# A change to a kernel

A Trainium2 kernel in raw Bass. Each change is traced through the code before it is run; then its result is given, and at the end why.

## The inputs

From the reference program:

~~~python
kernel_name = 'mk_macaron_d1_jaxref_r8_82bf64'
_drawn_inputs = setup_inputs
def setup_inputs(seed: int=0):
    np.random.seed(seed)
    _w = jnp.asarray
    def _L0_attn_setup():
        import jax, jax.numpy as jnp
        import numpy as np
        GAMMA = 0.96875
        H = 128
        B = 4
        L = 256
        key = jax.random.key(seed)
        k0, k1, k2, k3, k4 = jax.random.split(key, 5)
        x = jax.random.normal(k0, (B, L, H), dtype=jnp.float32)
        weight_q = jax.random.normal(k1, (H, H), dtype=jnp.float32) / H
        weight_k = jax.random.normal(k2, (H, H), dtype=jnp.float32) / H
        weight_v = jax.random.normal(k3, (H, H), dtype=jnp.float32) / H
        theta = jax.random.normal(k4, (H,), dtype=jnp.float32) / H
        return {'x': x, 'weight_q': weight_q, 'weight_k': weight_k, 'weight_v': weight_v, 'theta': theta}
    _L0_attn_in = _L0_attn_setup()
    def _L0_ffn_setup():
        import jax, jax.numpy as jnp
        import numpy as np
        B, S, D, H, E, F, K = (2, 128, 128, 16, 8, 512, 2)
        EPS = 1e-05
        def _layernorm(x, g, b):
            mu = jnp.mean(x, axis=-1, keepdims=True)
            var = jnp.mean(jnp.square(x - mu), axis=-1, keepdims=True)
            return (x - mu) * jax.lax.rsqrt(var + EPS) * g + b
        key = jax.random.key(seed)
        ks = jax.random.split(key, 12)
        w = lambda k, shape: jax.random.normal(k, shape, dtype=jnp.float32) * 0.02
        return {'x': jax.random.normal(ks[0], (B, S, D), dtype=jnp.float32), 'ln1_g': jnp.ones((D,), jnp.float32), 'ln1_b': jnp.zeros((D,), jnp.float32), 'ln2_g': jnp.ones((D,), jnp.float32), 'ln2_b': jnp.zeros((D,), jnp.float32), 'Wq': w(ks[1], (D, D)), 'Wk': w(ks[2], (D, D)), 'Wv': w(ks[3], (D, D)), 'Wo': w(ks[4], (D, D)), 'Wg': w(ks[5], (D, E)), 'W1': w(ks[6], (E, D, F)), 'b1': jnp.zeros((E, F), jnp.float32), 'W2': w(ks[7], (E, F, D)), 'b2': jnp.zeros((E, D), jnp.float32)}
    _L0_ffn_in = _L0_ffn_setup()
    _d = {'L0_attn_x': _L0_attn_in['x'], 'L0_attn_weight_q': _L0_attn_in['weight_q'], 'L0_attn_weight_k': _L0_attn_in['weight_k'], 'L0_attn_weight_v': _L0_attn_in['weight_v'], 'L0_attn_theta': _L0_attn_in['theta'], 'L0_ffn_ln1_g': _L0_ffn_in['ln1_g'], 'L0_ffn_ln1_b': _L0_ffn_in['ln1_b'], 'L0_ffn_ln2_g': _L0_ffn_in['ln2_g'], 'L0_ffn_ln2_b': _L0_ffn_in['ln2_b'], 'L0_ffn_Wq': _L0_ffn_in['Wq'], 'L0_ffn_Wk': _L0_ffn_in['Wk'], 'L0_ffn_Wv': _L0_ffn_in['Wv'], 'L0_ffn_Wo': _L0_ffn_in['Wo'], 'L0_ffn_Wg': _L0_ffn_in['Wg'], 'L0_ffn_W1': _L0_ffn_in['W1'], 'L0_ffn_b1': _L0_ffn_in['b1'], 'L0_ffn_W2': _L0_ffn_in['W2'], 'L0_ffn_b2': _L0_ffn_in['b2']}
    _x0 = _d['L0_attn_x']
    _d['L0_attn_x'] = jax.random.normal(jax.random.fold_in(jax.random.key(seed), 1), (4, 1024, 128), dtype=_x0.dtype)
    del _x0
    return _d
def setup_inputs(seed=0):
    import zlib
    import numpy as np
    out = dict(_drawn_inputs(seed))
    spreads = {'L0_ffn_ln1_g': (1.0, 0.6),
     'L0_ffn_ln1_b': (0.0, 0.8),
     'L0_ffn_ln2_g': (1.0, 0.6),
     'L0_ffn_ln2_b': (0.0, 0.737),
     'L0_ffn_b1': (0.0, 0.799),
     'L0_ffn_b2': (0.0, 0.444)}
    factors = {'L0_ffn_Wq': 8.0, 'L0_ffn_Wk': 8.0, 'L0_ffn_Wv': 8.0, 'L0_ffn_Wo': 8.0, 'L0_ffn_W1': 3.011}
    for name, (base, spread) in spreads.items():
        noise = np.random.default_rng([zlib.crc32(name.encode()), seed]).standard_normal(out[name].shape)
        drawn = base * np.exp(spread * noise) if base else spread * noise
        out[name] = jnp.asarray(drawn.astype(out[name].dtype))
    for name, factor in factors.items():
        out[name] = (out[name] * factor).astype(out[name].dtype)
    return out
~~~

## The kernel

This version passes the check below. Parts that the changes do not touch are left out, as marked.

~~~python
from contextlib import ExitStack
import concourse.bass as bass
from concourse import mybir
ALU = mybir.AluOpType
ACT = mybir.ActivationFunctionType
F32 = mybir.dt.float32
F32R = mybir.dt.float32r
BF16 = mybir.dt.bfloat16
AX = mybir.AxisListType
P = 128
D = 128
BATCH, SEQ = 4, 1024
TOK = BATCH * SEQ
# ... lines 14 to 16 left out
GH = 4
GROUPS = BATCH * HEADS // GH
KT = SEQ // P
ROWS = 64
# ... lines 21 to 106 left out
def macaron(nc, x_in, small_in, w, out):
    with ExitStack() as ctx:
        def sb(name, shape, dt=F32):
            return ctx.enter_context(nc.sbuf_tensor(name, shape, dt))
        def sem(name):
            return ctx.enter_context(nc.semaphore(name))
        x = sb("x", [P, TILES * D])
        qkv = sb("qkv", [P, 3 * TILES * D])
        cx = qkv[:, 0:TILES * D]
        wp = [sb(f"wp{i}", [P, W_COLS], F32R) for i in range(2)]
        w1p = [half[:, 0:EXPERTS * FF] for half in wp]
        w2p = [half[:, EXPERTS * FF:W_COLS] for half in wp]
        w_piece = sb("w_piece", [P, W_PIECE])
        small = sb("small", [P, sum(w for _, w in SMALL)])
        at = dict(zip([name for name, _ in SMALL], [sum(w for _, w in SMALL[:i]) for i in range(len(SMALL))]))
        part = {name: small[:, at[name]:at[name] + w] for name, w in SMALL}
        wqkv_sb, wo_sb, wg_sb, rw_sb, b2_sb, tab = (part[n] for n in ("wqkv", "wo", "wg", "rw", "b2", "table"))
        b1_sb = part["b1"].rearrange("p (e f) -> p e f", e=EXPERTS)
        cols = part["cols"]
        ident_b = sb("ident_b", [P, P], BF16)
        st = sb("st", [P, TILES * 6])
        mean = sb("mean", [P, TILES])
        var = sb("var", [P, TILES])
        rstd = sb("rstd", [P, TILES])
        rstd2 = sb("rstd2", [P, TILES])
        shift = sb("shift", [P, TILES])
        sd = sb("sd", [P, TILES])
        ta = sb("ta", [P, TILES])
        tb = sb("tb", [P, TILES])
        gate = sb("gate", [P, 8, 32])
        gs = sb("gs", [P, 8, 4])
        st2 = sb("st2", [P, 4, 6])
        mv2 = sb("mv2", [P, 4, 2])
        ln2c = sb("ln2c", [P, 4, 4])
        wts_t = sb("wts_t", [32, P])[:, :]
        state = sb("state", [P, BATCH * D])
        with ExitStack() as phase:
            def at_(name, shape, dt=F32):
                return phase.enter_context(nc.sbuf_tensor(name, shape, dt))
            pbuf = at_("pbuf", [P, 2, GH, 512])
            q0 = [at_(f"q0{i}", [P, 2, 512], BF16) for i in range(2)]
            qm = [at_(f"qm{i}", [P, 2, 512], BF16) for i in range(2)]
            ct = at_("ct", [P, 512])
            rest = at_("rest", [P, 2, KT * GH * DH])
            nmax = at_("nmax", [P, 2, 2, 16])
            negm = at_("negm", [P, 16])
            negr = at_("negr", [P, 16])
            rden = at_("rden", [P, 16])
            qst, vst, kpad = [None] * 2, [None] * 2, [None] * 2
# ... lines 156 to 162 stand in the diff
                return phase.enter_context(nc.sbuf_tensor(name, shape, dt))[:, :]
            hr = [at_(f"hr{i}", [P, 512]) for i in range(4)]
            hp = [[at_(f"hp{part}{i}", [P, 512], F32R) for i in range(8)] for part in range(2)]
            tmp = [at_(f"tmp{i}", [P, 512]) for i in range(2)]
            acc, *mtp_odd = (at_("acc", [P, 512]), at_("mtp01", [P, 512], F32R), at_("mtp11", [P, 512], F32R))
            mtp = [[at_(f"mtp{part}0", [P, 512], F32R), mtp_odd[part]] for part in range(2)]
            cbuf, cxt, x2, zn2, mtf = (at_(n, [P, 512]) for n in ("cbuf", "cxt", "x2", "zn2", "mtf"))
        with ExitStack() as phase:
            def at_(name, shape, dt=F32):
                return phase.enter_context(nc.sbuf_tensor(name, shape, dt))[:, :]
            zn = [at_(f"zn{i}", [P, 512]) for i in range(2)]
            ht = [at_(f"ht{i}", [P, 512]) for i in range(2)]
            rzt, rq, rk, rqd, rv, rkd = ([at_(f"{n}{i}", [P, 512]) for i in range(2)]
                                         for n in ("rzt", "rq", "rk", "rqd", "rv", "rkd"))
            ram = at_("ram", [P, 512])
        wbc = [qkv[:, 4096 * (i + 1):4096 * (i + 2)] for i in range(2)]
        w_dram = nc.dram_tensor("w_scratch", [2, 32, P], F32, kind="Internal").ap()
        ps = ctx.enter_context(nc.psum_tensor("ps", [P, 8, 512], F32))
        ident = tab[:, C_IDENT:C_IDENT + P]
        qkv5 = qkv[:, :].rearrange("p (a h n) -> p a h n", a=3, h=4)
        x_loaded = [sem(f"x_loaded{i}") for i in range(X_LOADS)]
        small_loaded, w_loaded, w_split, w_rest = (
            sem("small_loaded"), sem("w_loaded"), sem("w_split"), sem("w_rest"))
        consts_done, theta_z, theta_e = sem("consts_done"), sem("theta_z"), sem("theta_e")
        stats_done, var_ready, sd_ready, norm_ready = (sem("stats_done"), sem("var_ready"),
                                                       sem("sd_ready"), sem("norm_ready"))
        dve_seq, pool_seq = sem("dve_seq"), sem("pool_seq")
        zn_ready, zn_turned, ht_ready, qkv_done, qkv_stored = (
            sem("zn_ready"), sem("zn_turned"), sem("ht_ready"), sem("qkv_done"), sem("qkv_stored"))
        stacks_clear = sem("stacks_clear")
        kst_ready, qst_ready, vst_ready = sem("kst_ready"), sem("qst_ready"), sem("vst_ready")
        turned, turn_taken = sem("turned"), sem("turn_taken")
        max_filled, max_taken = sem("max_filled"), sem("max_taken")
        neg_ready = sem("neg_ready")
        s_filled, exp_done, pv_done, ct_ready = sem("s_filled"), sem("exp_done"), sem("pv_done"), sem("ct_ready")
        cbuf_ready, cx_turned, cxt_ready, wo_done, x2_ready, var2_ready, sd2_ready, norm2_ready = (
            sem("cbuf_ready"), sem("cx_turned"), sem("cxt_ready"), sem("wo_done"), sem("x2_ready"),
            sem("var2_ready"), sem("sd2_ready"), sem("norm2_ready"))
        zn2_ready, zn2_turned, mt_ready, logits_done, lm_ready, ex_ready, w_ready, w_turned, wt_ready = (
            sem("zn2_ready"), sem("zn2_turned"), sem("mt_ready"), sem("logits_done"), sem("lm_ready"),
            sem("ex_ready"), sem("w_ready"), sem("w_turned"), sem("wt_ready"))
        w_written, w_spread = sem("w_written"), sem("w_spread")
        mtf_ready, down_done, hh_ready, hl_even, hl_odd = (sem("mtf_ready"), sem("down_done"), sem("hh_ready"),
                                                           sem("hl_even"), sem("hl_odd"))
        h_filled, gelu_done, tmp_ready, tmp_added, out_turned, x_final = (
            sem("h_filled"), sem("gelu_done"), sem("tmp_ready"), sem("tmp_added"), sem("out_turned"),
            sem("x_final"))
        rz_ready, rz_turned, rzt_ready, rq_done, rk_done, rkv_done, rq_ready, rk_ready = (
            sem("rz_ready"), sem("rz_turned"), sem("rzt_ready"), sem("rq_done"), sem("rk_done"),
# ... lines 212 to 217 left out
        def group_view(a, g):
            return qkv[:, bass.ds(g * 256 + a * TILES * D, 256)].rearrange(
                "p (t h d) -> p t h d", t=KT, h=GH)
        def parts(eng, chain, room, a, g, dst, order):
            src = group_view(a, g)
            r = [room[:, i, :].rearrange("p (t h d) -> p t h d", t=KT, h=GH) for i in range(2)]
            def rows(j):
                return dst[:, :, :, 8 * j:8 * j + 8]
            level = [[j for j, part in enumerate(order) if part == n] for n in range(3)]
            for j in level[0][1:]:
                eng.tensor_copy(rows(j), src)
            chain.link(eng.tensor_copy(rows(level[0][0]), src))
            chain.link(eng.tensor_tensor(r[0], src, rows(level[0][0]), ALU.subtract))
            for j in level[1][1:]:
                eng.tensor_copy(rows(j), r[0])
            chain.link(eng.tensor_copy(rows(level[1][0]), r[0]))
            chain.link(eng.tensor_tensor(r[1], r[0], rows(level[1][0]), ALU.subtract))
            return eng.tensor_copy(rows(level[2][0]), r[1])
        @block.sync
        def _(sp):
            width = TILES * D // X_LOADS
            for i in range(X_LOADS):
                cut = slice(i * width, (i + 1) * width)
                sp.dma_start(x[:, cut], x_in[:, cut]).then_inc(x_loaded[i], 16)
            sp.dma_start(small[:, :], small_in).then_inc(small_loaded, 16)
            sp.dma_start(w_piece[:, :], w[:, 0:W_PIECE]).then_inc(w_loaded, 16)
            with sp.Fori(1, W_PIECES) as i:
                sp.wait_ge(w_rest, i)
                sp.dma_start(w_piece[:, :], w[:, bass.ds(i * W_PIECE, W_PIECE)]).then_inc(w_loaded, 16)
            def spread(layer, c, par):
                n = layer * CHUNKS + c
                sp.wait_ge(wt_ready, n + 1)
                sp.dma_start(w_dram[par], wts_t).then_inc(w_written, 16)
                sp.wait_ge(w_written, n * 16 + 16)
                if not (isinstance(c, int) and layer == 0 and c < 2):
                    sp.wait_ge(tmp_ready, n * 8 - 8)
                sp.dma_start(wbc[par], w_dram[par].rearrange("r t -> (r t)").partition_broadcast(P)
                             ).then_inc(w_spread, 16)
            def store(c):
                sp.wait_ge(x_final, CHUNKS + c + 1)
                cut = bass.ds(c * 512, 512)
                sp.dma_start(out[:, cut], x[:, cut]).then_inc(stored, 16)
            for layer in range(2):
                spread(layer, 0, 0)
                spread(layer, 1, 1)
                with sp.Fori(1, 4) as i:
                    for u in range(2):
                        if layer == 1:
                            store(i * 2 + (u - 2))
                        spread(layer, i * 2 + u, u)
            store(6)
            store(7)
            sp.wait_ge(stored, 16 * CHUNKS)
        @block.gpsimd
        def _(pool):
            def apart():
                pool.nop(nofuse=True)
# ... lines 275 to 281 stand in the diff
                pool.memset(kst[:, :, :, MAX_ROW:MAX_ROW + 3], 1.0)
                for i in range(2):
                    last = pool.memset(vst[i][:, :, :, DH:DH + 1], 1.0)
                chain.link(last)
                pool.nop(nofuse=True).then_inc(stacks_clear, 1)
            def body(layer, g, par, n):
                at = dict((name, i) for i, (name, _) in enumerate(turns(n)))
                before = turns_before(g) + layer * TURNS_OF_LAYER
                G = g + layer * GROUPS
                if 0 <= n + 1 < GROUPS:
                    if n >= 1 or layer:
                        pool.wait_ge(ct_ready, G * 2)
                        apart()
                    pool.tensor_copy(vst[(par + 1) % 2][:, :, :, 0:DH],
                                     group_view(2, g + 1)).then_inc(vst_ready, 1)
                if 1 <= n + 2 < GROUPS:
                    pool.wait_ge(turned, before + at["k_late"] + 1)
                    apart()
                    parts(pool, chain, rest, 1, g + 2, kst, K_PARTS).then_inc(kst_ready, 1)
                    if n >= 0:
                        pool.wait_ge(turned, before + at["qm_late"] + 1)
                        apart()
                    chain.link(pool.memset(qst[par][:, :, :, MAX_ROW:MAX_ROW + 3], 0.0))
                    parts(pool, chain, rest, 0, g + 2, qst[par], Q_PARTS).then_inc(qst_ready, 1)
            def attend(layer):
                constant_parts()
                pool.wait_ge(qkv_stored, layer * TILES + 2 * KT)
                body(layer, -1, 1, -1)
                pool.wait_ge(qkv_stored, (layer + 1) * TILES)
                body(layer, 0, 0, 0)
                with pool.Fori(0, 6) as i:
                    chain.loop(i, 18)
                    body(layer, i * 2 + 1, 1, 1)
                    body(layer, i * 2 + 2, 0, 2)
                    chain.end(6, 18)
                for g in range(13, GROUPS):
                    body(layer, g, g % 2, g)
                gather_cx(layer, 0)
                gather_cx(layer, 1)
            def gather_cx(layer, c):
                n = layer * CHUNKS + c
                if isinstance(c, int) and c == 0:
                    pool.wait_ge(pv_done, (layer * GROUPS + GROUPS - 1) * 16)
                if not isinstance(c, int) or c or layer:
                    pool.wait_ge(cx_turned, n)
                    apart()
                pool.tensor_copy(cbuf.rearrange("p (t h n) -> p h t n", t=4, h=4),
                                 cx.rearrange("p (h n) -> p h n", h=4)[:, :, bass.ds(c * 128, 128)]
                                 .rearrange("p h (t n) -> p h t n", t=4)).then_inc(cbuf_ready, 1)
# ... lines 331 to 354 left out
            def mix(layer):
                pool.wait_ge(turn_taken, (layer + 1) * TAKES_OF_LAYER)
# ... lines 357 to 366 left out
                    pool.tensor_tensor(rqd[u].rearrange("p (b t) -> p b t", b=BATCH),
                                       rq[u].rearrange("p (b t) -> p b t", b=BATCH),
                                       tab[:, C_ROW:C_ROW + P].unsqueeze(1).broadcast_to([P, BATCH, P]),
                                       ALU.mult).then_inc(rqd_ready, 1)
                with pool.Fori(0, KT // 2) as i:
                    one(i * 2, 0)
                    one(i * 2 + 1, 1)
                pool.wait_ge(rx_done, KT)
            pool.memset(state[:, :], 0.0)
            pool.wait_ge(small_loaded, 16)
            for layer in range(2):
                attend(layer)
                mix(layer)
                if layer == 0:
                    retain()
        @block.scalar
        def _(act):
            def std(n):
                act.wait_ge(var_ready, n)
                act.activation(sd[:, :], ta[:, :], ACT.Sqrt).then_inc(sd_ready, 1)
            def normed(dst, c, n):
                if not isinstance(c, int) or n > 1:
                    act.wait_ge(zn_turned, n - 1)
                for j in range(4):
                    t = c * 4 + j
                    last = act.activation(dst[:, j * D:(j + 1) * D], x[:, bass.ds(t * D, D)], ACT.Identity,
                                          scale=rstd2[:, bass.ds(t, 1)], bias=shift[:, bass.ds(t, 1)])
                last.then_inc(zn_ready, 1)
            def keep_qkv(layer, t, bank):
                act.wait_ge(qkv_done, layer * TILES + t + 1)
                act.activation(qkv5[:, :, :, bass.ds(t * 32, 32)],
                               ps[:, bank, 0:3 * D].rearrange("p (a h n) -> p a h n", a=3, h=4),
                               ACT.Copy).then_inc(qkv_stored, 1)
            def project(layer):
                n = layer * CHUNKS
                std(3 * layer + 1)
                std(3 * layer + 2)
                act.wait_ge(norm_ready, 2 * layer + 1)
                normed(zn[0], 0, n)
                normed(zn[1], 1, n + 1)
                for c in range(EARLY):
                    for j in range(4):
                        keep_qkv(layer, c * 4 + j, j)
                    if c < EARLY - 1:
                        normed(zn[c % 2], c + 2, n + c + 2)
            def take_turn(name, par, count, both):
                act.wait_ge(turned, count)
                src = ps[:, 7, :].bitcast(BF16).rearrange("p (a n) -> p a n", a=2)
                if name in ("k_early", "k_late"):
# ... lines 416 to 424 stand in the diff
                last.then_inc(turn_taken, 1)
            def body(layer, g, par, n):
                G = g + layer * GROUPS
                at = {s: (name, i) for i, (name, s) in enumerate(turns(n))}
                before = turns_before(g) + layer * TURNS_OF_LAYER
                aside = dict(zip((2, 5, 6, 8, 11), chain_parts(layer, 0))) if n == GROUPS - 1 else {}
                projects = projections(n)
                banks = (0, 1, 4, 5) if n == GROUPS - 1 else (0, 1, 0, 1)
                def between(s):
                    if s in aside:
                        aside[s]()
                    if (s == 1 and n >= 1) or (s == 9 and 0 <= n < GROUPS):
                        act.wait_ge(pv_done, G * 16 + (s - 1))
                        act.activation(ct[:, :], ps[:, 6, :], ACT.Copy).then_inc(ct_ready, 1)
                    if s == 5 and layer == 0 and -1 <= n < GROUPS - 1:
                        act.wait_ge(w_loaded, g * 16 + 32)
                        act.activation(wp[0][:, bass.ds((g + 1) * W_PIECE, W_PIECE)], w_piece[:, :],
                                       ACT.Copy).then_inc(w_split, 1)
                    if s in at and not at[s][0].startswith("ctx"):
                        take_turn(at[s][0], par, before + (at[s][1] + 1), n == -1)
                for s in range(16 if n < GROUPS else 3):
                    if 0 <= n < GROUPS:
                        for u in range(GH):
                            if u == 2:
                                between(s)
                            act.wait_ge(s_filled, G * 64 + (4 * s + u + 1))
                            if u == 0 and (n > 0 or s > 1 or layer):
                                act.wait_ge(pv_done, G * 16 + (s - 1))
                            act.activation(pbuf[:, s % 2, u, :], ps[:, banks[u], :], ACT.Exp,
                                           scale=SCALE).then_inc(exp_done, 1)
                    else:
                        between(s)
                    for what, c, j in projects[s]:
                        if what == "turn":
                            act.wait_ge(zn_turned, layer * CHUNKS + c + 1)
                            act.activation(ht[c % 2], ps[:, 6, :], ACT.Identity, scale=cols[:, 0:1],
                                           bias=cols[:, 1:2]).then_inc(ht_ready, 1)
                            if c == EARLY:
                                normed(zn[(c + 1) % 2], c + 1, layer * CHUNKS + c + 1)
                        else:
                            keep_qkv(layer, c * 4 + j, j % 2)
                            if j == 3 and c + 2 < CHUNKS:
                                normed(zn[c % 2], c + 2, layer * CHUNKS + c + 2)
            def gelus(layer, c, after):
                n = layer * CHUNKS + c
                for k in range(BLOCKS):
                    act.wait_ge(h_filled, n * 32 + (k + 1))
                    if k >= 4 or not (isinstance(c, int) and c == 0 and layer == 0):
                        act.wait_ge(hh_ready, n * 32 + (k - 3))
# ... lines 474 to 478 left out
            def chain_parts(layer, c):
                n = layer * CHUNKS + c
                bank = chain_banks(c)[0]
                def copy_cx():
                    act.wait_ge(cx_turned, n + 1)
                    act.activation(cxt, ps[:, bank, :], ACT.Copy).then_inc(cxt_ready, 1)
# ... lines 485 to 509 left out
            def retain():
# ... lines 511 to 523 left out
                def operands(c, u, first):
# ... lines 525 to 527 left out
                    act.activation(rq[u], ps[:, 0, :], ACT.Copy, scale=cols[:, 7:8]).then_inc(rq_ready, 1)
                    act.wait_ge(rk_done, c + 1)
                    act.activation(rk[u], ps[:, 1, :], ACT.Copy).then_inc(rk_ready, 1)
                    act.wait_ge(rkv_done, c + 1)
                    act.activation(rkd[u].rearrange("p (b d) -> p b d", b=BATCH),
                                   ps[:, 2:4, :].rearrange("p a (b n) -> p (a b) n", b=2)[:, :, D:2 * D],
                                   ACT.Copy, scale=tab[:, C_COL:C_COL + 1]).then_inc(rkd_ready, 1)
# ... lines 535 to 554 left out
        def _(dve):
# ... lines 556 to 601 left out
                parts(dve, chain, room, 0, 0, qst[0], Q_PARTS).then_inc(qst_ready, 1)
            def neg_step(layer, g, par, half, k):
                col = qst[par][:, 4 * half:4 * half + 4, :, :]
                a = negm[:, :].rearrange("p (t h) -> p t h", t=4)
                r = negr[:, :].rearrange("p (t h) -> p t h", t=4)
                part = [col[:, :, :, MAX_ROW + i] for i in range(3)]
                if k == 0:
                    link = dve.tensor_tensor(negm[:, :], nmax[:, half, 0, :], nmax[:, half, 1, :], ALU.min)
                elif k == 1:
                    link = dve.tensor_copy(part[0], a)
                elif k == 2:
                    link = dve.tensor_tensor(r, a, part[0], ALU.subtract)
                elif k == 3:
                    link = dve.tensor_copy(part[1], r)
                elif k == 4:
                    link = dve.tensor_tensor(a, r, part[1], ALU.subtract)
                else:
                    dve.tensor_copy(part[2], a).then_inc(neg_ready, 1)
                    return
                chain.mark(link)
            def body(layer, g, par, n):
                G = g + layer * GROUPS
                at = {s: (name, i) for i, (name, s) in enumerate(turns(n))}
                before = turns_before(g) + layer * TURNS_OF_LAYER
                aside = {}
                if n == GROUPS - 1:
                    aside = dict(zip((3, 4, 6, 8, 9, 11, 12, 13, 14, 15), chain_parts(layer, 0, 0)))
                steps = []
                def next_step():
                    if steps:
                        half, k = steps.pop(0)
                        if k == 0:
                            dve.wait_ge(max_taken, (G + 1) * 64 + (0 if half else 32))
                        else:
                            chain.need()
                        neg_step(layer, g if half else g + 1, par if half else (par + 1) % 2, half, k)
                for s in range(16 if n < GROUPS else 3):
                    half, kh, j = s // 8, s % 8 // 4, s % 4
                    if s == 0 and 0 <= n < GROUPS:
                        steps += [(1, k) for k in range(6)]
                    if s == 8 and 0 <= n + 1 < GROUPS:
                        steps += [(0, k) for k in range(6)]
                    for u in range(0, GH, 2):
                        next_step()
                        if 0 <= n + 1 < GROUPS:
                            dve.wait_ge(max_filled, (G + 1) * 64 + (4 * s + u + 2))
                            dve.tensor_reduce(nmax[:, half, kh, 4 * j + u:4 * j + u + 2], ps[:, 2 + u:4 + u, :],
                                              AX.X, ALU.max, negate=True).then_inc(max_taken, 2)
                        if u == 0 and n != -1 and s in at and at[s][0] in ("k_early", "k_late"):
                            name, i = at[s]
# ... lines 652 to 659 stand in the diff
                        dve.tensor_tensor(wp[1][:, cut], w_piece[:, :], wp[0][:, cut].bitcast(F32),
                                          ALU.subtract).then_inc(w_rest, 1)
                    if s in aside:
                        aside[s]()
                    if s in at and at[s][0].startswith("ctx"):
                        name, i = at[s]
                        half_done = 1 if name == "ctx1" else 0
                        dve.wait_ge(turned, before + i + 1)
                        src = ps[:, 7, :].rearrange("p (t h n) -> p t h n", t=4, h=GH)
                        rd = rden[:, :].rearrange("p (t h) -> p t h", t=4)
                        chain.link(dve.reciprocal(rd, src[:, :, :, DH]))
                        g2 = g if name == "ctx0" else g - 1
                        dve.tensor_tensor(
                            cx[:, bass.ds(g2 * 256 + half_done * 128, 128)].rearrange(
                                "p (t h n) -> p t h n", t=4, h=GH),
                            src[:, :, :, 0:DH], rd.unsqueeze(3).broadcast_to([P, 4, GH, DH]),
                            ALU.mult).then_inc(turn_taken, 1)
            def attend(layer):
                for g in (-2, -1, 0):
                    body(layer, g, g % 2, g)
                with dve.Fori(0, 6) as i:
                    chain.loop(i, 24)
                    body(layer, i * 2 + 1, 1, 1)
                    body(layer, i * 2 + 2, 0, 2)
                    chain.end(6, 24)
                for g in range(13, GROUPS + 1):
                    body(layer, g, g % 2, g)
            g3 = [gate[:, i, :].rearrange("p (t e) -> p t e", t=4) for i in range(8)]
            rank = tab[:, C_RANK:C_RANK + EXPERTS].unsqueeze(1).broadcast_to([P, 4, EXPERTS])
            def bc(i):
                return gs[:, i, :].unsqueeze(2).broadcast_to([P, 4, EXPERTS])
            def chain_parts(layer, c, par):
                n = layer * CHUNKS + c
                bank, products = chain_banks(c)
                def recompute():
                    if not (isinstance(c, int) and c == 0 and layer == 0):
                        dve.wait_ge(zn2_ready, n)
                    for j in range(4):
                        t = c * 4 + j
                        last = dve.tensor_scalar(x2[:, j * D:(j + 1) * D], x[:, bass.ds(t * D, D)],
                                                 mean[:, bass.ds(t, 1)], rstd[:, bass.ds(t, 1)],
                                                 ALU.subtract, ALU.mult)
                    chain.mark(last)
                def residual():
                    chain.need()
                    dve.wait_ge(wo_done, n + 1)
                    xs = x[:, bass.ds(c * 512, 512)]
                    chain.link(dve.tensor_tensor(x2, ps[:, products, :], x2, ALU.add))
                    for j in range(4):
# ... lines 709 to 732 left out
                def top(src, value, onehot):
                    chain.link(dve.tensor_reduce(gs[:, value, :], src, AX.X, ALU.max))
                    chain.link(dve.tensor_tensor(g3[6], src, bc(value), ALU.is_equal))
# ... lines 736 to 884 left out
        def _(pe):
            mm = pe.matmul
            def turn4(bank, src):
                for j in range(4):
                    last = pe.transpose(ps[:, bank, j * P:(j + 1) * P], src[:, j * P:(j + 1) * P], ident)
# ... lines 890 to 893 left out
                turn4(bank, zn[c % 2]).then_inc(zn_turned, 1)
            def project_tile(layer, c, j, bank, ago):
                pe.wait_ge(ht_ready, layer * CHUNKS + c + 1)
                if layer or c * 4 + j >= ago:
                    pe.wait_ge(qkv_stored, layer * TILES + c * 4 + (j + 1 - ago))
                mm(ps[:, bank, 0:3 * D], ht[c % 2][:, j * P:(j + 1) * P], wqkv_sb[:, :], start=True,
                   stop=True).then_inc(qkv_done, 1)
            def project(layer):
                project_turn(layer, 0, 6)
                project_turn(layer, 1, 7)
                for c in range(EARLY):
                    for j in range(4):
                        if j == 3 and 1 <= c < EARLY - 1:
                            project_turn(layer, c + 1, 6 + (c + 1) % 2)
                        project_tile(layer, c, j, j, 4)
            def turn(layer, name, par, G, count, first):
                if not first:
                    pe.wait_ge(turn_taken, count)
                if name in ("ctx0", "ctx1"):
                    pe.wait_ge(ct_ready, G * 2 + (1 if name == "ctx0" else 0))
                    turn4(7, ct[:, :]).then_inc(turned, 1)
                    return
                if name in ("k_early", "q_early"):
                    pe.wait_ge(kst_ready if name == "k_early" else qst_ready, G + 3)
                if name == "qm_late":
                    pe.wait_ge(neg_ready, G * 2 + 2)
                if name == "qm_early":
                    pe.wait_ge(neg_ready, G * 2 + 3)
                src, half = {"k_late": (kst, 1), "k_early": (kst, 0), "q_late": (qst[(par + 1) % 2], 1),
                             "q_early": (qst[par], 0), "qm_late": (qst[par], 1),
                             "qm_early": (qst[(par + 1) % 2], 0)}[name]
                dst = ps[:, 7, :].bitcast(BF16).rearrange("p (a n) -> p a n", a=2)
                for pair in range(2):
                    for t in range(4):
                        last = pe.transpose(dst[:, pair, t * P:(t + 1) * P],
                                            src[:, 4 * half + t, 2 * pair:2 * pair + 2, :], ident_b[:, :])
                last.then_inc(turned, 1)
            def body(layer, g, par, n):
                G = g + layer * GROUPS
                at = {s: (name, i) for i, (name, s) in enumerate(turns(n))}
                before = takes_before(g) + layer * TAKES_OF_LAYER
                attends, takes_max = 0 <= n < GROUPS, 0 <= n + 1 < GROUPS
                aside = dict(zip((2, 4, 8, 10, 14), chain_parts(layer, 0))) if n == GROUPS - 1 else {}
                projects = projections(n)
                banks, ago = ((0, 1, 4, 5), 4) if n == GROUPS - 1 else ((0, 1, 0, 1), 2)
                if n == 0:
                    pe.wait_ge(qkv_stored, (layer + 1) * TILES)
                def score(s, u):
                    if n or s or u > 1 or layer:
# ... lines 943 to 956 stand in the diff
                    if s == 0:
                        pe.wait_ge(vst_ready, G + 1)
                    if s % 8 == 0 and (s or n or layer):
                        pe.wait_ge(ct_ready, G * 2 + s // 8)
                    for u in range(GH):
                        last = mm(ps[32 * u:32 * u + 32, 6, :], vst[par][:, s % 8, u, :], pbuf[:, s % 2, u, :],
                                  start=(s % 8 == 0), stop=(s % 8 == 7))
                    last.then_inc(pv_done, 1)
                for s in range(16 if n < GROUPS else 3):
                    if s in aside:
                        aside[s]()
                    if s in at:
                        turn(layer, at[s][0], par, G, before + (takes_upto(n, at[s][0]) - takes(at[s][0])),
                             n == -2 and at[s][1] == 0 and not layer)
                    if s == 0 and n > -2 and n < GROUPS:
                        pe.wait_ge(turn_taken, before)
                    if s == 4 and takes_max:
                        pe.wait_ge(turn_taken, before + takes_upto(n, "k_late"))
                    if s == 8 and takes_max:
# ... lines 976 to 982 stand in the diff
                        if what[0] == "m" and takes_max:
                            top(s, int(what[1]))
                    if s == 0:
                        if n >= 1:
                            weigh(15, G - 1, (par + 1) % 2)
                    elif attends:
                        weigh(s - 1, G, par)
                    for what, c, j in projects[s]:
                        if what == "turn":
                            project_turn(layer, c, 6)
                        else:
                            project_tile(layer, c, j, j % 2, 2)
            def chain_parts(layer, c):
                n = layer * CHUNKS + c
                first = isinstance(c, int) and c == 0
                bank, products = chain_banks(c)
                def turn_cx():
                    pe.wait_ge(cbuf_ready, n + 1)
                    if isinstance(c, int) and c == 1:
                        pe.wait_ge(turn_taken, (layer + 1) * TAKES_OF_LAYER)
                    elif first:
                        pe.wait_ge(max_taken, (layer + 1) * GROUPS * 64)
                    else:
                        pe.wait_ge(wt_ready, n)
                    turn4(bank, cbuf).then_inc(cx_turned, 1)
                def project_out():
                    pe.wait_ge(cxt_ready, n + 1)
                    if not first:
                        pe.wait_ge(lm_ready, n)
                    for j in range(4):
                        last = mm(ps[:, products, j * P:(j + 1) * P], cxt[:, j * P:(j + 1) * P], wo_sb[:, :],
                                  start=True, stop=True)
                    last.then_inc(wo_done, 1)
                def turn_zn2():
                    pe.wait_ge(zn2_ready, n + 1)
                    if not isinstance(c, int):
                        pe.wait_ge(x_final, n - 1)
                    turn4(bank, zn2).then_inc(zn2_turned, 1)
                def logits():
                    pe.wait_ge(mtf_ready, n + 1)
                    for j in range(4):
                        last = mm(ps[:, products, j * EXPERTS:(j + 1) * EXPERTS], mtf[:, j * P:(j + 1) * P],
                                  wg_sb[:, :], start=True, stop=True)
                    last.then_inc(logits_done, 1)
                def turn_w():
                    pe.wait_ge(w_ready, n + 1)
                    pe.transpose(ps[0:32, bank, 0:P], gate[:, 7, :], ident).then_inc(w_turned, 1)
                return turn_cx, project_out, turn_zn2, logits, turn_w
            def turn_out(layer, c):
# ... lines 1032 to 1040 left out
            def experts(layer, c, par, at):
                n = layer * CHUNKS + c
                w1v = [half.rearrange("p (e f) -> p e f", e=EXPERTS) for half in w1p]
                def hidden(k):
# ... lines 1045 to 1052 left out
                    cut = slice(k % FB * P, (k % FB + 1) * P)
                    for i, (a, b) in enumerate(((0, 0), (0, 1), (1, 0))):
                        last = mm(ps[:, k % 4, :], w1v[a][:, k // FB, cut], mtp[b][par], start=(i == 0),
# ... lines 1056 to 1065 left out
            def down(n, k, first):
# ... lines 1067 to 1071 left out
                w2v = [half.rearrange("p (e f d) -> p e f d", e=EXPERTS, f=FB) for half in w2p]
                for i, (a, b) in enumerate(((0, 0), (0, 1), (1, 0))):
                    last = mm(ps[:, 4 + e % 2, :], w2v[a][:, e, f, :], hp[b][k % 8], start=(f == 0 and i == 0),
# ... lines 1075 to 1091 left out
            def retain():
# ... lines 1093 to 1098 left out
                def products(c, u):
                    pe.wait_ge(rzt_ready, c + 1)
                    mm(ps[:, 0, :], rw_sb[:, 0:D], rzt[u], start=True, stop=True).then_inc(rq_done, 1)
                    mm(ps[:, 1, :], rw_sb[:, D:2 * D], rzt[u], start=True, stop=True).then_inc(rk_done, 1)
                    for b in range(BATCH):
                        last = mm(ps[:, 2 + b // 2, b % 2 * 256:b % 2 * 256 + 256], rzt[u][:, b * P:(b + 1) * P],
                                  rw_sb[:, 2 * D:4 * D], start=True, stop=True)
                    last.then_inc(rkv_done, 1)
                def step(c, u, first=False, last=False):
                    if not last:
                        turn_z(c + 1, 1 - u)
                    cuts = [slice(b * P, (b + 1) * P) for b in range(BATCH)]
# ... lines 1111 to 1114 left out
                    for cut in cuts:
                        end = mm(ps[:, 4, cut], rk[u][:, cut], rq[u][:, cut], start=True, stop=True)
# ... lines 1117 to 1123 left out
                    if not last:
                        for cut in cuts:
                            end = mm(ps[:, 6, cut], rkd[u][:, cut], rv[u][:, cut], start=True, stop=True)
# ... lines 1127 to 1131 left out
                    for cut in cuts:
                        mm(ps[:, 5, cut], ram[:, cut], rv[u][:, cut], start=True, stop=False)
                        end = mm(ps[:, 5, cut], rqd[u][:, cut], state[:, cut], start=False, stop=True)
# ... lines 1135 to 1175 left out
def kernel(**inputs):
# ... lines 1177 to 1187 left out
    return r.results[0]["result"].reshape(P, TILES, D).transpose(1, 0, 2).reshape(BATCH, SEQ, D)
~~~

## The check

Each version is built for the chip and then run in the instruction-level simulator with its race detector on. The run must end, and the outputs must be finite and agree with the reference within bounds. A version can fail by a data race, a semaphore race, a deadlock, NaN or inf, wrong values, a read of memory that it has not written, or a refusal by the build. The simulator fills memory that was never written with NaN and refuses most reads of bytes that still belong to an earlier tile.

## Change 1, to the kernel above

~~~diff
--- before.py
+++ after.py
@@ -156,7 +156,7 @@
             for i in (1, 0):
                 qst[i] = at_(f"qst{i}", [P, KT, GH, ROWS], BF16)
                 vst[i] = at_(f"vst{i}", [P, KT, GH, 32])
-                kpad[i] = at_(f"kpad{i}", [P, GH, SEQ], BF16)
+                kpad[i] = at_(f"kpad{i}", [P, GH // 2, SEQ], BF16)
             kst = at_("kst", [P, KT, GH, ROWS], BF16)
         with ExitStack() as phase:
             def at_(name, shape, dt=F32):
@@ -275,7 +275,6 @@
             chain = Chain(pool, pool_seq, apart)
             def constant_parts():
                 for i in range(2):
-                    pool.memset(kpad[i][:, :, :].bitcast(F32), 0.0)
                     pool.memset(vst[i][:, :, :, :], 0.0)
                     pool.memset(qst[i][:, :, :, :].bitcast(F32), 0.0)
                 chain.link(pool.memset(kst[:, :, :, :].bitcast(F32), 0.0))
@@ -416,9 +415,9 @@
                     kh = 512 * (name == "k_late")
                     k2 = (par + (name == "k_late")) % 2
                     if both:
-                        act.activation(kpad[k2][64:128, 1:GH:2, kh:kh + 512], src[64:128, :, :],
+                        act.activation(kpad[k2][:, 1, kh:kh + 512], src[:, 1, :],
                                        ACT.Copy).then_inc(turn_taken, 1)
-                    last = act.activation(kpad[k2][0:64, 0:GH:2, kh:kh + 512], src[0:64, :, :], ACT.Copy)
+                    last = act.activation(kpad[k2][:, 0, kh:kh + 512], src[:, 0, :], ACT.Copy)
                 else:
                     dst = {"q_early": q0[0], "q_late": q0[1], "qm_early": qm[0], "qm_late": qm[1]}[name]
                     last = act.activation(dst[:, :, :], src, ACT.Copy)
@@ -652,8 +651,8 @@
                             late = name == "k_late"
                             dve.wait_ge(turned, before + i + 1)
                             src = ps[:, 7, :].bitcast(BF16).rearrange("p (a n) -> p a n", a=2)
-                            dve.tensor_copy(kpad[(par + late) % 2][64:128, 1:GH:2, 512 * late:512 * late + 512],
-                                            src[64:128, :, :]).then_inc(turn_taken, 1)
+                            dve.tensor_copy(kpad[(par + late) % 2][:, 1, 512 * late:512 * late + 512],
+                                            src[:, 1, :]).then_inc(turn_taken, 1)
                     if s == 7 and layer == 0 and -1 <= n < GROUPS - 1:
                         dve.wait_ge(w_split, g + 2)
                         cut = bass.ds((g + 1) * W_PIECE, W_PIECE)
@@ -943,14 +942,16 @@
                         pe.wait_ge(exp_done, G * 64 + (4 * s + u + 1 - (ago if s else 2)))
                     if n == GROUPS - 1 and s == 0 and u == 2:
                         pe.wait_ge(max_taken, (layer + 1) * GROUPS * 64)
-                    mm(ps[:, banks[u], :], kpad[par][:, u, s % 8 * P:(s % 8 + 1) * P], qm[s // 8][:, u // 2, :],
-                       start=True, stop=True).then_inc(s_filled, 1)
+                    rows = slice(u % 2 * ROWS, u % 2 * ROWS + ROWS)
+                    mm(ps[:, banks[u], :], kpad[par][rows, u // 2, s % 8 * P:(s % 8 + 1) * P],
+                       qm[s // 8][rows, u // 2, :], start=True, stop=True).then_inc(s_filled, 1)
                 def top(s, u):
                     half, kh, j = s // 8, s % 8 // 4, s % 4
                     if n >= 0 or s or layer:
                         pe.wait_ge(max_taken, G * 64 + (64 + 4 * s + u - 3))
-                    mm(ps[:, 2 + u, :], q0[half][:, u // 2, j * P:(j + 1) * P],
-                       kpad[(par + 1) % 2][:, u, kh * 512:kh * 512 + 512], start=True,
+                    rows = slice(u % 2 * ROWS, u % 2 * ROWS + ROWS)
+                    mm(ps[:, 2 + u, :], q0[half][rows, u // 2, j * P:(j + 1) * P],
+                       kpad[(par + 1) % 2][rows, u // 2, kh * 512:kh * 512 + 512], start=True,
                        stop=True).then_inc(max_filled, 1)
                 def weigh(s, G, par):
                     pe.wait_ge(exp_done, G * 64 + (4 * s + 4))
@@ -976,7 +977,7 @@
                         pe.wait_ge(turn_taken, before + takes_upto(n, "q_late"))
                     if s == 8 and attends:
                         pe.wait_ge(turn_taken, before + takes_upto(n, "qm_late"))
-                    order = ("s0", "m0", "s1", "m1", "m2", "s2", "m3", "s3")
+                    order = ("s0", "m1", "m0", "s1", "s2", "m3", "m2", "s3")
                     for what in order:
                         if what[0] == "s" and attends:
                             score(s, int(what[1]))
~~~

### Trace

1. The hunks, in order.
   - Allocation: `kpad[i]` shrinks from `[P, GH, SEQ]` to `[P, GH // 2, SEQ]` BF16, so tiles allocated after `kpad1` move.
   - `constant_parts`: the `kpad` memset goes; the `vst`, `qst` and `kst` memsets stay.
   - ACT `take_turn`: the split of PSUM bank 7 changes from partitions 0:64 / 64:128 to pair 0 / pair 1, each over all partitions. It is still one or two `turn_taken` increments.
   - DVE `body`: its half becomes `src[:, 1, :]` into `kpad[..][:, 1, ..]`.
   - PE `score` and `top`: the contraction is cut to 64 rows, on `rows` and pair `u // 2`.
   - PE `order`: now s0, m1, m0, s1, s2, m3, m2, s3.

2. Layout. The transpose takes `src[:, 4 * half + t, 2 * pair:2 * pair + 2, :]`, so a head is 64 output partitions. Pair 0 holds heads 0 and 1 at rows 0:64 and 64:128; pair 1 holds heads 2 and 3. For u=3, `rows` is 64:128 and the pair is 1, which is head 3 on both K and Q. The old product multiplied the other 64 rows by zero, so the sum is the same.

3. Are any `kpad` bytes read unwritten after the memset is removed? Pairs 0 and 1, all 128 partitions and both 512-column halves are written by the k turns. Their source `kst` is memset over all 64 columns and then filled. For n == -1 ACT writes both pairs; otherwise ACT writes pair 0 and DVE pair 1. PE waits on `turn_taken` totals that count both takes, as at `takes_upto(n, "k_late")` before s=4. This closes on those waits.

4. Operands. Both matmul operands start at 0 or 64 together, with K=64 and 128 output partitions. The Trainium skill's TensorE page ties the row tile to the operand start partition, and 0 and 64 are allowed. The copies have shape `[128, 512]` on both sides and write SBUF, so the PSUM write rule does not arise.

5. Could two row tiles write one bank together? With banks (0,1,0,1), s0 and s2 use bank 0 with rows 0:64; s1 and s3 use bank 1 with rows 64:128. Tops use banks 2 and 4 with the lower rows, and 3 and 5 with the upper. At n=15, banks (0,1,4,5) keep the same parity. No bank is shared by the two row tiles within this sequence, and `weigh` writes bank 6 with K=128.

6. The new order and its counts. `top` waits for `G*64 + 64 + 4s + u - 3`. At s=1 beyond that base: m1 needs 2, m0 needs 1, m3 needs 4, m2 needs 3. DVE increments `max_taken` by 2, so 2 means banks 2 and 3 were taken and 4 means all were. DVE's first wait at s=1 is 4s+2=6, reached only after m1 and m0. The second, 8, comes after m3 and m2. At s=15 the same relation gives 62 and 64. Each wait therefore covers its two banks.

7. Does moving m2 behind s2 make a cycle? With `ago` 2, s2 waits for `exp_done` 4s+1, the exponent of s0. That exponent needs s0 and `pv_done` of `weigh(s-2)`, both already issued. It needs neither m2 nor m3 of this step. `between(s)` comes after exponents 0 and 1, so s2 and s3 do not wait on it. At s=5 the `w_loaded` wait rests on DVE's s=7 of the preceding body, whose tops PE issued earlier. There is no cycle.

8. Moved tiles. Counting from the phase base, with DH=8: the small tiles end at 29120, `qst1` ends at 33216, `vst1` at 37312, `kpad1` now at 41408, `qst0` at 45504, `vst0` at 49600, `kpad0` at 53696 and `kst` at 57792. The feed-forward phase, if it reuses that base, has `mtp00` from 51200, `cbuf` from 55296, `cxt` from 57344 and `x2` from 59392.

9. Does early work in group 15 now hit live bytes? `cbuf` lands on `kst` instead of `kpad0`. Pool writes it after `pv_done` of `15*16`, which PE reaches past its last `k_late` transpose in body 14. `cxt` follows `cx_turned`. `x2`, written by DVE without a wait for layer 0, is now beyond `kst`. `mtp00` falls on dead `kpad0`. `kpad1`, live in group 15, lies under hidden-layer tiles only. For layer 1, the ACT and DVE writes follow `turned`, itself after the `kst` fills behind Pool's memset; some of the waits behind that are in left-out lines. No fault appears here.

10. Bank 7 during k turns. For n other than -1, ACT runs `act.wait_ge(turned, count)` and then copies `src[:, 0, :]`. DVE runs `dve.wait_ge(turned, before + i + 1)` and then copies `src[:, 1, :]`. `src` is `ps[:, 7, :].bitcast(BF16)` as `(a n)`, so pair 0 is bytes 0:1024 and pair 1 is bytes 1024:2048 of the same 2 KiB bank, on partitions 0:127 both times. Before the change, ACT read quadrants 0 and 1 while DVE read quadrants 2 and 3.

11. Does anything order these two reads? ACT's increment to `turn_taken` is waited on by PE (and by Pool at the start of a layer's `mix`), not by DVE before its copy. DVE's is not awaited by ACT. ACT arrives in `between(s)` after two exponents; DVE arrives after its first reduce at u=0. Those are different chains, neither containing the other. Both start from the same `turned` value. Only n == -1 is serial, since ACT does both copies and DVE skips it.

12. Is a read beside a read harmless? The Trainium skill's PSUM page says no: ScalarE reading while VectorE reads one bank × quadrant raises `PSUM_COLLISION`, even at disjoint columns, while different quadrants run clean. The old split kept to different quadrants; the new one shares all four, on most k_early and k_late turns from body -2 on.

13. Weighing. Layout, initialization, counts and moved storage hold on the printed lines. The one fault met is the unordered ACT and DVE access to bank 7, in the same quadrants, beginning with the first k turn. The forecast is a PSUM bank conflict, reported under data race. The remaining doubt is whether the detector reports a pair of reads.

Verdict before the run: it fails with a data race (chance of passing: 27 in 100).

### Result

The version failed with a data race.

~~~text
PsumBankConflict: PSUM bank conflict (core 0): Activation READ(ps) and the earlier DVE READ(ps) both use PSUM bank 7, partitions 0-31, and nothing orders them: the earlier instruction is DVE instruction #69 and engine Activation is only synchronized with DVE instructions through #60.
Prior Instruction I-5740 : DVE TensorCopy wait:S[turned]>=1 out=[dt.bfloat16@kpad0_set+1024:[[2048, 128], [1, 512]]] in=[dt.bfloat16@ps_set+7680:[[8192, 128], [1, 512]]]  update:S[turn_taken]++1
Current Instruction I-1517 : ACT Activation wait:S[turned]>=1 out=[dt.bfloat16@kpad0_set:[[2048, 128], [1, 512]]] in=[dt.bfloat16@ps_set+7168:[[8192, 128], [1, 512]], 0, 1, 0] func=ActivationFunctionType.Copy  update:S[turn_taken]++1
~~~

## Trying a fix

Steps 10 to 12 found this fault: DVE #69 reads `src[:, 1, :]` and Activation reads `src[:, 0, :]` of bank 7, both on partitions 0-31, each after only `turned`>=1. A repair can separate quadrants or order the reads; splitting by partitions, both pairs each, needs no semaphore.

~~~diff
--- before.py
+++ after.py
@@ -416,7 +416,7 @@
                     k2 = (par + (name == "k_late")) % 2
                     if both:
-                        act.activation(kpad[k2][:, 1, kh:kh + 512], src[:, 1, :],
+                        act.activation(kpad[k2][64:128, :, kh:kh + 512], src[64:128, :, :],
                                        ACT.Copy).then_inc(turn_taken, 1)
-                    last = act.activation(kpad[k2][:, 0, kh:kh + 512], src[:, 0, :], ACT.Copy)
+                    last = act.activation(kpad[k2][0:64, :, kh:kh + 512], src[0:64, :, :], ACT.Copy)
                 else:
                     dst = {"q_early": q0[0], "q_late": q0[1], "qm_early": qm[0], "qm_late": qm[1]}[name]
@@ -652,6 +652,6 @@
                             dve.wait_ge(turned, before + i + 1)
                             src = ps[:, 7, :].bitcast(BF16).rearrange("p (a n) -> p a n", a=2)
-                            dve.tensor_copy(kpad[(par + late) % 2][:, 1, 512 * late:512 * late + 512],
-                                            src[:, 1, :]).then_inc(turn_taken, 1)
+                            dve.tensor_copy(kpad[(par + late) % 2][64:128, :, 512 * late:512 * late + 512],
+                                            src[64:128, :, :]).then_inc(turn_taken, 1)
                     if s == 7 and layer == 0 and -1 <= n < GROUPS - 1:
                         dve.wait_ge(w_split, g + 2)
~~~

ACT now reads quadrants 0 and 1 and DVE quadrants 2 and 3 of bank 7. Together they still fill both pairs of the packed `kpad`, with matching `[64, 2, 512]` shapes and unchanged `turn_taken` counts. No wait is added, so no new cycle arises. The remaining risk is a second fault that the first hid, in the moved tiles, the row-tiled products or layer 1 waits in left-out lines; the printed lines show none. Chance of passing: 88 in 100.

The patched version passed the check.

The pass confirms the cause: wherever both engines copy one k turn, ACT now stays on partitions 0-63 and DVE on 64-127, and the fault is cured with no wait added. The sentence that ACT reads quadrants 0 and 1 and DVE quadrants 2 and 3 does not hold for n == -1: there DVE makes no copy, and ACT alone reads all four quadrants in two copies. The overlap of the two engines stays; only the change's split of the copies by pair is given up. It also confirms, in the simulator alone, the packed `kpad`, the removed memset and the new order together, none of them tested singly. The patched version was not run on a chip.

## Why change 1 failed

The rule that decides is on the Trainium skill's PSUM page: ScalarE and VectorE conflict per bank × 32-partition quadrant, whatever columns they read. Before the change the partition split of the k turns alone kept the two copies apart, with ACT on 0-63 and DVE on 64-127. A chip would be harmed where the reads coincide: the page measured `PSUM_COLLISION` and wrong data read.

The trace in hindsight. The forecast before the first run was right. Steps 10 to 12 decided it: same bank, same quadrants, no wait between the two copies.

Step 11 is false for body -2: "ACT arrives in `between(s)` after two exponents; DVE arrives after its first reduce". At n=-2 neither `0 <= n < GROUPS` nor `0 <= n + 1 < GROUPS` holds, so there is no exponent and no reduce. The copies are unordered all the same.

Step 9 says `kpad1` "lies under hidden-layer tiles only". By step 8's offsets it spans 37312 to 41408, and on the same base the first `tmp` tile starts at 40960, an overlap of 448 bytes. Step 9 also leans on left-out lines.

The failing run settles step 13's doubt: a pair of reads is reported.

To carry over. When a copy out of PSUM shared by ScalarE and VectorE is re-split from partitions to columns, check bank × 32-partition quadrant for both engines: where nothing orders the two copies, disjoint columns do not separate them, and two reads already conflict.
